# A change to a kernel

A Trainium2 kernel in Tile for eight cores. Each change is traced through the code before it is run; then its result is given, and at the end why.

## The inputs

From the reference program:

~~~python
kernel_name = 'mk_adj_preln_d2_adj_r2_860890'
~~~

The reference program's inputs, by name, type and shape, before any split over the cores:

~~~text
x: bfloat16 [2048, 256]
adj: bfloat16 [2048, 2048]
L0_gnn_W: bfloat16 [256, 256]
L0_gnn_attn_l: bfloat16 [256, 1]
L0_gnn_attn_r: bfloat16 [256, 1]
L1_gnn_W1: bfloat16 [256, 64]
L1_gnn_W2: bfloat16 [64, 64]
L1_gnn_W3: bfloat16 [256, 64]
L1_gnn_U1: bfloat16 [2, 256, 256]
L1_gnn_U2: bfloat16 [2, 256, 256]
L1_gnn_U3: bfloat16 [2, 256, 256]
L1_gnn_gamma: bfloat16 [256]
L1_gnn_beta: bfloat16 [256]
~~~

## The kernel

This version passes the check below.

~~~python
import math
import numpy as np
import concourse.bass as bass
from concourse import mybir
from concourse.masks import make_identity
AF = mybir.ActivationFunctionType
OP = mybir.AluOpType
AX = mybir.AxisListType
ET = mybir.EngineType
bf = mybir.dt.bfloat16
f32 = mybir.dt.float32
N_BIS = 8
RANGE = math.log(20480.0)
W = 258
def input_shard_spec():
    eight = ("core_a", "core_b", "hbm")
    return {"x": (eight, None), "adj": (eight, None)}
def kernel(tc, ins, outs):
    nc = tc.nc
    V, S, G, T = nc.vector, nc.scalar, nc.gpsimd, nc.tensor
    S.preload_act_table_set("natural_log_exp_and_others")
    with (
        tc.sbuf_pool(name="p", bufs=1) as p,
        tc.sbuf_pool(name="w2", bufs=2) as w2,
        tc.psum_pool(name="pb", bufs=1) as pb,
        tc.psum_pool(name="pa", bufs=2) as pa,
    ):
        def mk(shape, dt, name):
            return p.tile(shape, dt, name=name)
        turn = [0]
        def big(shape, dt=f32):
            u = turn[0]
            turn[0] = (u + 1) % 3
            return pb.tile(shape, dt, name="big%d" % u, offset=4096 * u)
        def single(u):
            return [pb.tile([128, 512], f32, name="f%d%d" % (u, k), offset=4096 * u + 2048 * k) for k in range(2)]
        def sm(shape, dt=f32):
            return pa.tile(shape, dt, name="sm")
        as_, aall = mk([128, 4], f32, "as_"), mk([128, 8, 4], f32, "aall")
        hs, hall = mk([128, 2, W], bf, "hs"), mk([128, 8, 2, W], bf, "hall")
        xs, xall = mk([128, 2, W], bf, "xs"), mk([128, 8, 2, W], bf, "xall")
        xas, xaall = mk([128, 2, W], bf, "xas"), mk([128, 8, 2, W], bf, "xaall")
        ks = [mk([64, 256], bf, "ks%d" % s) for s in range(2)]
        kall = [mk([128, 8, 256], bf, "kall%d" % s) for s in range(2)]
        fbs, fball = mk([128, 2, 512], bf, "fbs"), mk([128, 8, 2, 512], bf, "fball")
        css, csall = mk([128, 16], f32, "css"), mk([128, 16], f32, "csall")
        os_, oall = mk([128, 2, 256], bf, "os_"), mk([128, 8, 2, 256], bf, "oall")
        shared = [t[:] for t in (aall, hall, xall, xaall, fball, csall)] + [oall[:, :, 0], oall[:, :, 1]] + [k[0:64] for k in kall]
        with (
            tc.manual_schedule(engines={ET.PE, ET.DVE, ET.Activation, ET.Pool}),
            tc.collective(replica_groups=[list(range(8))], shared_outs=shared, sems=10) as cc,
        ):
            sems = list(cc.sems)
            def gather(dst, src):
                waits.append(send(dst, src))
                wait()
            waits = []
            def wait():
                cc.wait_inc(*waits[0][:2], acquire=[waits[0][2]])
                waits.pop(0)
            def send(dst, src):
                sem = sems.pop(0)
                d = dst.rearrange("p r a b -> p r (a b)") if len(dst.shape) == 4 else dst
                s = src.rearrange("p a b -> p (a b)") if len(src.shape) == 3 else src
                n = cc.remote_dma_broadcast_einops(d, s, remote_sem=sem, repeat="R p f -> S p R f")
                return sem, n, dst
            x = mk([128, 2, 256], bf, "x")
            adj = mk([128, 2, 2048], bf, "adj")
            Ws = mk([128, 2, 256], bf, "Ws")
            alr = mk([128, 2, 2], bf, "alr")
            W1, W3 = mk([128, 2, 64], bf, "W1"), mk([128, 2, 64], bf, "W3")
            Wm2 = mk([64, 64], bf, "Wm2")
            gam, bet = mk([128, 256], bf, "gam"), mk([128, 256], bf, "bet")
            U = [mk([128, 2, 2, 256], bf, "U%d" % k) for k in range(3)]
            ld = nc.sync.dma_start
            ld(out=x[:], in_=ins["x"].rearrange("(t p) d -> p t d", p=128))
            ld(out=Ws[:], in_=ins["L0_gnn_W"].rearrange("(b p) o -> p b o", p=128))
            for k, nm in enumerate(("L0_gnn_attn_l", "L0_gnn_attn_r")):
                ld(out=alr[:, :, k:k + 1], in_=ins[nm].rearrange("(b p) o -> p b o", p=128))
            for t in range(2):
                ld(out=adj[:, t, :], in_=ins["adj"][t * 128:(t + 1) * 128, :])
            ld(out=W1[:], in_=ins["L1_gnn_W1"].rearrange("(b p) o -> p b o", p=128))
            ld(out=Wm2[:], in_=ins["L1_gnn_W2"][:, :])
            ld(out=W3[:], in_=ins["L1_gnn_W3"].rearrange("(b p) o -> p b o", p=128))
            TT = range(2)
            dum = mk([128, 512], bf, "dum")
            V.memset(dum[:], 0.0)
            idf = mk([128, 128], f32, "idf")
            idb = mk([128, 128], bf, "idb")
            idh = mk([128, N_BIS, 128], bf, "idh")
            make_identity(nc, idf[:])
            V.tensor_copy(idb[:], idf[:])
            one = mk([128, 1], bf, "one")
            neg = mk([128, 1], bf, "neg")
            sg = mk([128, 4], bf, "sg")
            kq_ = [mk([128, 4], f32, "kq%d" % k) for k in TT]
            eps = mk([128, 1], f32, "eps")
            mid = mk([128, 1], f32, "mid")
            G.memset(eps[:], 1e-5)
            G.memset(mid[:], -0.5 * RANGE)
            G.memset(one[:], 1.0)
            G.memset(neg[:], -1.0)
            for b in (sg, *kq_, as_):
                G.memset(b[:], 0.0)
            for b in (hs, xs, xas):
                G.memset(b[:, :, 256:258], 1.0)
            qT = [mk([128, 256], bf, "qT%d" % s) for s in range(2)]
            xm1 = mk([128, 2, 256], f32, "xm1")
            G.tensor_scalar(xm1[:], x[:], 1.0, None, OP.subtract)
            G.memset(kall[0][64:128], 0.0)
            G.memset(kall[0][64:65], 1.0)
            for q in qT:
                G.memset(q[64:128], 0.0)
            def warm(k, small=False):
                if k:
                    ps = sm([128, 512]) if small else big([128, 512])
                    for _ in range(k):
                        T.matmul(ps[:], lhsT=dum[:, 0:128], rhs=dum[:], start=True, stop=True)
            fill = []
            post = []
            def slot(k):
                for _ in range(k):
                    if post:
                        post.pop(0)()
                    if fill:
                        fill.pop(0)()
            def flush():
                while fill or post:
                    slot(1)
            WARM = (7, 19, 4, 0, 0, 0, 5, 3)
            warm(WARM[6])
            mv0 = mk([128, 2, 2], f32, "mv0")
            st0 = mk([128, 2, 6], f32, "st0")
            tmp0 = mk([128, 2, 256], f32, "tmp0")
            h0 = mk([128, 2, 256], bf, "h0")
            rs0 = mk([128, 2], f32, "rs0")
            WT = mk([128, 2, 256], bf, "WT")
            Wa = mk([128, 2, 2], bf, "Wa")
            h0T = mk([128, 2, 256], bf, "h0T")
            V.bn_stats(st0[:, 0, :], x[:, 0, :])
            V.bn_stats(st0[:, 1, :], x[:, 1, :])
            V.bn_aggr(mv0[:, 0, :], st0[:, 0, :])
            V.bn_aggr(mv0[:, 1, :], st0[:, 1, :])
            S.activation(rs0[:], mv0[:, :, 1], AF.Ln, bias=eps[:])
            S.activation(rs0[:], rs0[:], AF.Exp, scale=-0.5)
            psw = sm([128, 2, 2, 128], bf)
            for t in range(2):
                for b in range(2):
                    T.transpose(psw[:, b, t, :], Ws[:, t, b * 128:(b + 1) * 128], idb[:])
            warm(WARM[7])
            S.activation(WT[:], psw[:].rearrange("p b t i -> p b (t i)"), AF.Copy)
            for t in range(2):
                V.tensor_scalar(tmp0[:, t, :], x[:, t, :], mv0[:, t, 0:1], 0.0, OP.subtract, OP.max)
            pw = sm([128, 2, 2])
            for b in range(2):
                for o in range(2):
                    T.matmul(pw[:, b, :], lhsT=WT[:, o, b * 128:(b + 1) * 128], rhs=alr[:, o, :], start=o == 0, stop=o == 1)
            S.activation(Wa[:], pw[:], AF.Copy)
            ph0 = sm([128, 2, 2, 128], bf)
            for t in range(2):
                V.tensor_scalar(h0[:, t, :], tmp0[:, t, :], rs0[:, t:t + 1], None, OP.mult)
                for b in range(2):
                    T.transpose(ph0[:, b, t, :], h0[:, t, b * 128:(b + 1) * 128], idb[:])
            V.tensor_copy(h0T[:], ph0[:].rearrange("p b t i -> p b (t i)"))
            pab = big([128, 2, 512])
            pa2 = sm([128, 2])
            ph = big([128, 2, 512])
            for b in range(2):
                T.matmul(pab[:, 1, 0:256], lhsT=Wa[:, b, 1:2].to_broadcast([128, 128]), rhs=h0T[:, b, :], start=b == 0, stop=b == 1)
            for t in range(2):
                for b in range(2):
                    T.matmul(pa2[:, t:t + 1], lhsT=h0T[:, b, t * 128:(t + 1) * 128], rhs=Wa[:, b, 1:2], start=b == 0, stop=b == 1)
            V.tensor_reduce(as_[:, 2:3], pab[:, 1, 0:256], AX.X, OP.max)
            V.tensor_copy(as_[:, 0:2], pa2[:])
            waits.append(send(aall[:], as_[:]))
            for t in range(2):
                for b in range(2):
                    T.matmul(ph[:, t, 0:256], lhsT=h0T[:, b, t * 128:(t + 1) * 128], rhs=Ws[:, b, :], start=b == 0, stop=b == 1)
            V.tensor_copy(hs[:, 0, 0:256], ph[:, 0, 0:256])
            S.activation(hs[:, 1, 0:256], ph[:, 1, 0:256], AF.Copy)
            waits.append(send(hall[:], hs[:]))
            for k in range(3):
                G.dma_start(out=U[k][:], in_=ins["L1_gnn_U%d" % (k + 1)].rearrange("s (b p) o -> p s b o", p=128))
            G.dma_start(out=gam[:], in_=ins["L1_gnn_gamma"][:].partition_broadcast(128))
            G.dma_start(out=bet[:], in_=ins["L1_gnn_beta"][:].partition_broadcast(128))
            wait()
            for b in range(2):
                T.matmul(pab[:, 0, 0:256], lhsT=Wa[:, b, 0:1].to_broadcast([128, 128]), rhs=h0T[:, b, :], start=b == 0, stop=b == 1)
            a1b = mk([128, 256], f32, "a1b")
            S.activation(a1b[:], pab[:, 0, 0:256], AF.Copy)
            adjT = mk([128, 16, 256], bf, "adjT")
            psT = [None, None]
            def adjtr(g, t):
                if t == 0:
                    psT[g] = big([128, 8, 256], bf)
                for k in range(8):
                    j = 8 * g + k
                    T.transpose(psT[g][:, k, t * 128:(t + 1) * 128], adj[:, t, j * 128:(j + 1) * 128], idb[:])
            adjtr(0, 0)
            adjtr(0, 1)
            def adjev(q, eng):
                src = psT[q // 2][:, 4 * (q % 2):4 * (q % 2) + 4, :]
                if eng is V:
                    V.tensor_copy(adjT[:, 4 * q:4 * q + 4, :], src)
                else:
                    S.activation(adjT[:, 4 * q:4 * q + 4, :], src, AF.Copy)
            W1T = mk([64, 2, 128], bf, "W1T")
            W12 = mk([128, 2, 64], bf, "W12")
            psq = sm([64, 2, 128], bf)
            for b in range(2):
                T.transpose(psq[:, b, :], W1[:, b, :], idb[:])
            adjev(0, S)
            S.activation(W1T[:], psq[:], AF.Copy)
            a2x = mk([128, 1], f32, "a2x")
            bj = mk([128, 8, 2], f32, "bj")
            sp = mk([128, 256], f32, "sp")
            rj, F2 = mk([128, 16], f32, "rj"), mk([128, 16], f32, "F2")
            E2 = mk([128, 256], bf, "E2")
            V.tensor_reduce(a2x[:], aall[:, :, 2], AX.X, OP.max)
            V.tensor_scalar(sp[:], a1b[:], a2x[:], 0.0, OP.add, OP.max)
            V.tensor_scalar(bj[:], aall[:, :, 0:2], a2x[:], None, OP.subtract)
            S.activation(E2[:], sp[:], AF.Exp, scale=-0.8)
            bjf = bj[:].rearrange("p a b -> p (a b)")
            S.activation(rj[:], bjf, AF.Exp, scale=0.8)
            S.activation(F2[:], bjf, AF.Exp, scale=0.2)
            t13 = mk([128, 4, 256], bf, "t13")
            for j in (14, 15):
                G.tensor_scalar(t13[:, j - 12, :], E2[:], rj[:, j:j + 1], F2[:, j:j + 1], OP.max, OP.mult)
            wait()
            adjev(1, S)
            adjtr(1, 0)
            adjtr(1, 1)
            warm(WARM[0])
            pwq = sm([128, 2, 64])
            for b in range(2):
                T.matmul(pwq[:, b, :], lhsT=W1T[:, b, :], rhs=Wm2[:], start=True, stop=True)
            pcs = sm([128, 16])
            for j in range(16):
                for t in range(2):
                    T.matmul(pcs[:, j:j + 1], lhsT=adj[:, t, j * 128:(j + 1) * 128], rhs=one[:], start=t == 0, stop=t == 1)
            adjev(2, S)
            adjev(3, S)
            S.activation(W12[:], pwq[:], AF.Copy)
            S.activation(css[:], pcs[:], AF.Copy)
            mu = [mk([128, 16, 2, 66], bf, "mu%d" % t) for t in TT]
            sem = sems.pop(0)
            n = cc.remote_dma_broadcast_einops(csall[:], css[:], remote_sem=sem, rearrange="R p (S f) -> S p (R f)")
            cc.wait_inc(sem, n, acquire=[csall[:]])
            for n in range(N_BIS):
                G.tensor_scalar(idh[:, n, :], idf[:], 2.0 ** -(n + 2), None, OP.mult)
            for b in mu:
                G.memset(b[:, :, :, 64:66], 1.0)
            G.memset(kall[1][64:128], 0.0)
            G.memset(kall[1][64:65], 1.0)
            po = [sm([128, 257]) for t in range(2)]
            t4 = mk([128, 16, 256], bf, "t4")
            t1 = [None] * 4
            def l0a(g):
                if g == 3:
                    t1[g] = t13
                else:
                    t1[g] = w2.tile([128, 4, 256], bf, name="t1")
                for k in range(4 if g < 3 else 2):
                    j = 4 * g + k
                    V.tensor_scalar(t1[g][:, k, :], E2[:], rj[:, j:j + 1], F2[:, j:j + 1], OP.max, OP.mult)
            def l0b(g, a, b):
                V.tensor_tensor(t4[:, 4 * g + a:4 * g + b, :], t1[g][:, a:b, :], adjT[:, 4 * g + a:4 * g + b, :], OP.mult)
            l0a(0)
            for g in range(4):
                if g < 3:
                    l0a(g + 1)
                js = range(4 * g, 4 * g + 4)
                if g < 3:
                    l0b(g, 0, 4)
                    order = [(j, t) for j in js for t in TT]
                else:
                    l0b(g, 0, 2)
                    l0b(g, 2, 4)
                    order = [(j, t) for t in TT for j in js]
                for j, t in order:
                    T.matmul(po[t][:], lhsT=t4[:, j, t * 128:(t + 1) * 128], rhs=hall[:, j // 2, j % 2, 0:257], start=j == 0, stop=j == 15)
            prs = sm([128, 2])
            for t in TT:
                for j in range(16):
                    T.matmul(prs[:, t:t + 1], lhsT=adjT[:, j, t * 128:(t + 1) * 128], rhs=one[:], start=j == 0, stop=j == 15)
            warm(WARM[1])
            x1 = mk([128, 2, 256], f32, "x1")
            rd = mk([128, 2], f32, "rd")
            mv1 = mk([128, 2, 2], f32, "mv1")
            st1 = mk([128, 2, 6], f32, "st1")
            rs1 = mk([128, 2], f32, "rs1")
            xT = mk([128, 2, 256], bf, "xT")
            ez = mk([128, 2, 256], f32, "ez")
            rl = mk([128, 2, 256], f32, "rl")
            for t in TT:
                V.tensor_scalar(rd[:, t:t + 1], po[t][:, 256:257], 1e-9, None, OP.add)
            V.reciprocal(rd[:], rd[:])
            for t in TT:
                S.activation(ez[:, t, :], po[t][:, 0:256], AF.Exp, scale=rd[:, t:t + 1])
            V.scalar_tensor_tensor(rl[:, 1, :], po[1][:, 0:256], rd[:, 1:2], xm1[:, 1, :], OP.mult, OP.add)
            S.activation(rl[:, 0, :], po[0][:, 0:256], AF.Relu, scale=rd[:, 0:1])
            V.scalar_tensor_tensor(ez[:, 0, :], ez[:, 0, :], 1.0, xm1[:, 0, :], OP.min, OP.add)
            V.tensor_tensor(rl[:, 1, :], rl[:, 1, :], xm1[:, 1, :], OP.max)
            V.tensor_tensor(x1[:, 0, :], ez[:, 0, :], rl[:, 0, :], OP.add)
            V.bn_stats(st1[:, 0, :], x1[:, 0, :])
            V.scalar_tensor_tensor(x1[:, 1, :], ez[:, 1, :], 1.0, rl[:, 1, :], OP.min, OP.add)
            V.bn_aggr(mv1[:, 0, :], st1[:, 0, :])
            V.bn_stats(st1[:, 1, :], x1[:, 1, :])
            V.bn_aggr(mv1[:, 1, :], st1[:, 1, :])
            for t in TT:
                S.activation(rs1[:, t:t + 1], mv1[:, t, 1:2], AF.Ln, bias=eps[:])
                S.activation(rs1[:, t:t + 1], rs1[:, t:t + 1], AF.Exp, scale=-0.5)
            for t in TT:
                V.tensor_scalar(ez[:, t, :], x1[:, t, :], mv1[:, t, 0:1], 0.0, OP.subtract, OP.max)
                V.tensor_scalar(xs[:, t, 0:256], ez[:, t, :], rs1[:, t:t + 1], None, OP.mult)
            def xtr(src, dst, t):
                ps = big([128, 2, 128], bf)
                for b in range(2):
                    T.transpose(ps[:, b, :], src[:, t, b * 128:(b + 1) * 128], idb[:])
                if t:
                    V.tensor_copy(dst[:, :, t * 128:(t + 1) * 128], ps[:])
                else:
                    S.activation(dst[:, :, t * 128:(t + 1) * 128], ps[:], AF.Copy)
            def kproj(s, xt, t, pk):
                for b in range(2):
                    T.matmul(pk[:, t, 0:128], lhsT=W3[:, b, :], rhs=xt[:, b, t * 128:(t + 1) * 128], start=b == 0, stop=b == 1)
                if t:
                    V.tensor_copy(ks[s][:, 128:256], pk[:, 1, 0:128])
                else:
                    S.activation(ks[s][:, 0:128], pk[:, 0, 0:128], AF.Copy)
            def qproj(s, xt):
                pq = big([64, 256])
                for b in range(2):
                    T.matmul(pq[:], lhsT=W12[:, b, :], rhs=xt[:, b, :], start=b == 0, stop=b == 1)
                S.activation(qT[s][0:64], pq[:], AF.Copy)
            pk = big([64, 2, 512])
            xtr(xs, xT, 0)
            warm(2, True)
            xtr(xs, xT, 1)
            kproj(0, xT, 0, pk)
            warm(2, True)
            kproj(0, xT, 1, pk)
            qproj(0, xT)
            warm(WARM[2])
            waits.append(send(kall[0][0:64], ks[0][:]))
            waits.append(send(xall[:], xs[:]))
            wait()
            wait()
            rc = mk([128, 2, 2], f32, "rc")
            cs = mk([128, 2], f32, "cs")
            V.tensor_reduce(cs[:], csall[:].rearrange("p (r f) -> p f r", r=8), AX.X, OP.add)
            for t in TT:
                V.tensor_scalar(rc[:, t, 0:1], prs[:, t:t + 1], 1.0, 1e-12, OP.add, OP.max)
                V.tensor_scalar(rc[:, t, 1:2], cs[:, t:t + 1], 1.0, 1e-12, OP.add, OP.max)
            V.reciprocal(rc[:], rc[:])
            x1b = mk([128, 2, 256], f32, "x1b")
            G.tensor_tensor(x1b[:], x1[:], bet[:, None, :].to_broadcast([128, 2, 256]), OP.add)
            eT = mk([128, 2, 16, 128], bf, "eT")
            lg = mk([128, 2, 1024], bf, "lg")
            fm = [mk([128, 16, 128], bf, "mf%d" % t) for t in TT]
            me = [mk([128, 16, 128], bf, "me%d" % t) for t in TT]
            def attend(s, xx, early, finish):
                nm = "a%d" % s
                q = qT[s]
                kf = kall[s][:].rearrange("p r i -> p (r i)")
                nmx = mk([128, 2], bf, nm + "nmx")
                mx = mk([128, 2, 2], f32, nm + "mx")
                nc9 = mk([128, 2], f32, nm + "nc9")
                F = mk([128, 4], f32, nm + "F")
                turn[0] = 0
                def row(t, c):
                    ps = big([128, 1024])
                    for h in range(2):
                        T.matmul(ps[:, h * 512:(h + 1) * 512], lhsT=q[:, t * 128:(t + 1) * 128], rhs=kf[:, c * 1024 + h * 512:c * 1024 + (h + 1) * 512], start=True, stop=True)
                    return ps
                def fold(o, ps):
                    V.tensor_tensor(lg[:, 1, :], lg[:, 0, :], ps[:], OP.max)
                    w = 512
                    while w >= 128:
                        V.tensor_tensor(lg[:, 1, 0:w], lg[:, 1, 0:w], lg[:, 1, w:2 * w], OP.max)
                        w //= 2
                    V.tensor_reduce(o, lg[:, 1, 0:128], AX.X, OP.max, negate=True)
                def ev(c, ps):
                    S.activation(lg[:, c, :], ps[:], AF.Copy)
                def negmax():
                    V.tensor_scalar(nmx[:, 0:1], mx[:, 0, 0:1], mx[:, 0, 1:2], -1.0, OP.max, OP.mult)
                def bcmax(t):
                    ps = sm([128, 128])
                    T.matmul(ps[:], lhsT=nmx[:, t:t + 1].to_broadcast([128, 128]), rhs=idb[:], start=True, stop=True)
                    return ps
                def expT(t, c):
                    ps = big([128, 8, 128])
                    for k in range(8):
                        j = 8 * c + k
                        T.matmul(ps[:, k, :], lhsT=kf[:, j * 128:(j + 1) * 128], rhs=q[:, t * 128:(t + 1) * 128], start=True, stop=True)
                    S.activation(eT[:, t, 8 * c:8 * c + 8, :], ps[:], AF.Exp)
                ps00, ps01, ps10 = row(0, 0), row(0, 1), row(1, 0)
                V.tensor_reduce(mx[:, 0, 0:1], ps00[:], AX.X, OP.max)
                ev(0, ps10)
                ps11 = row(1, 1)
                V.tensor_reduce(mx[:, 0, 1:2], ps01[:], AX.X, OP.max)
                negmax()
                warm(WARM[3 + s], True)
                slot(FILL0[0])
                pn = bcmax(0)
                S.activation(q[64:65, 0:128], pn[64:65, :], AF.Copy)
                expT(0, 0)
                expT(0, 1)
                fold(nmx[:, 1:2], ps11)
                slot(FILL0[1])
                pn = bcmax(1)
                slot(FILL0[2])
                def uni(t, c):
                    V.tensor_scalar(mu[t][:, 8 * c:8 * c + 8, :, 0:64], eT[:, t, 8 * c:8 * c + 8, :].rearrange("p j (h i) -> p j h i", h=2), math.exp(-0.5 * RANGE), None, OP.is_ge)
                def sl(h):
                    return slice(64 * h, 64 * h + 64)
                def fmm(t, h, m, w):
                    for j in range(16):
                        T.matmul(dg[2 * t + h][:, 0:w], lhsT=eT[:, t, j, :], rhs=m[:, j, 0:w], start=j == 0, stop=j == 15)
                def uf(t):
                    for h in TT:
                        fmm(t, h, mu[t][:, :, h, :], 65)
                        if h == 0:
                            S.activation(nc9[:, t:t + 1], dg[2 * t][:, 64:65], AF.Copy, scale=-0.9)
                V.tensor_copy(q[64:65, 128:256], pn[64:65, :])
                uni(0, 0)
                uni(0, 1)
                expT(1, 0)
                expT(1, 1)
                (f0, f1), (k0, k1), (f2, f3) = single(2), single(0), single(1)
                dg = [f0, f1, f2, f3]
                kb = [k0, k1]
                uf(0)
                slot(FILL0[3])
                tbs = [None] * 4
                tbf = [None] * 2
                pend = []
                def upd(i, n):
                    t, h = i // 2, i % 2
                    junk = w2.tile([128, 64], f32, name="junk")
                    V.tensor_tensor_reduce(junk[sl(h)], dg[i][sl(h), 0:64], idf[sl(h), sl(h)], 1.0, 0.0, OP.mult, OP.add, F[sl(h), i:i + 1])
                    ident = idh[:, n - 1, sl(h)]
                    o = kb[h][:, t * 64:t * 64 + 64]
                    if n > 1:
                        lk = kq_[(n - 1) % 2][:, i:i + 1].bitcast(bf)[:, 1:2]
                        T.matmul(o, lhsT=lk.to_broadcast([128, 128]), rhs=idb[:, sl(h)], start=True, stop=False)
                    if n == N_BIS:
                        T.matmul(o, lhsT=neg[:].to_broadcast([128, 128]), rhs=ident, start=False, stop=False)
                    S.activation(sg[sl(h), i:i + 1], F[sl(h), i:i + 1], AF.Sign, bias=nc9[sl(h), t:t + 1])
                    drain()
                    T.matmul(o, lhsT=sg[:, i:i + 1].to_broadcast([128, 128]), rhs=ident, start=n == 1, stop=True)
                    if n < N_BIS:
                        tbs[i] = w2.tile([128, 64], bf, name="tb%d" % i)
                        d = tbs[i][:]
                    else:
                        if h == 0:
                            tbf[t] = w2.tile([128, 128], bf, name="tbf%d" % t)
                        d = tbf[t][:, sl(h)]
                    def tail():
                        S.activation(d, o, AF.Exp, scale=RANGE, bias=mid[:])
                        if n < N_BIS:
                            k = kq_[n % 2]
                            S.activation(k[sl(h), i:i + 1], sg[sl(h), i:i + 1], AF.Identity, scale=2.0 ** -(n + 1), bias=kq_[1 - n % 2][sl(h), i:i + 1] if n > 1 else 0.0)
                    pend.append(tail)
                def drain():
                    while pend:
                        pend.pop(0)()
                def mask(i, n):
                    t, h = i // 2, i % 2
                    m = w2.tile([128, 16, 64], bf, name="m%d" % i)
                    V.tensor_tensor(m[:], eT[:, t, :, sl(h)], tbs[i][:, None, :].to_broadcast([128, 16, 64]), OP.is_ge)
                    fmm(t, h, m, 64)
                uni(1, 0)
                upd(0, 1)
                upd(1, 1)
                drain()
                uni(1, 1)
                uf(1)
                for n in range(2, N_BIS + 1):
                    if s == 0 and n == 7:
                        flush()
                        wait()
                        step2_fills()
                    mask(0, n)
                    if n == 2:
                        upd(2, 1)
                    upd(3, n - 1)
                    slot(FILL(n, 0))
                    mask(1, n)
                    upd(0, n)
                    slot(FILL(n, 1))
                    mask(2, n)
                    upd(1, n)
                    slot(FILL(n, 2))
                    mask(3, n)
                    upd(2, n)
                    slot(FILL(n, 3))
                ap = [None, None]
                def fmask(t, a, b):
                    V.tensor_tensor(fm[t][:, a:b, :], eT[:, t, a:b, :], tbf[t][:, None, :].to_broadcast([128, b - a, 128]), OP.is_ge)
                def fmul(t, a, b):
                    V.tensor_tensor(me[t][:, a:b, :], fm[t][:, a:b, :], eT[:, t, a:b, :], OP.mult)
                    if a == 0:
                        ap[t] = big([128, 257])
                    for j in range(a, b):
                        T.matmul(ap[t][:], lhsT=me[t][:, j, :], rhs=xx[:, j // 2, j % 2, 0:257], start=j == 0, stop=j == 15)
                fmask(0, 0, 8)
                upd(3, N_BIS)
                drain()
                slot(2) if s == 0 else flush()
                fmul(0, 0, 8)
                fmask(0, 8, 16)
                slot(1)
                fmul(0, 8, 16)
                fmask(1, 0, 12)
                slot(1)
                early(ap, 0)
                fmul(1, 0, 8)
                early(ap, 1)
                fmul(1, 8, 12)
                early(ap, 2)
                fmask(1, 12, 16)
                early(ap, 3)
                fmul(1, 12, 16)
                finish(ap)
            ZA = mk([128, 2, 256], f32, "ZA")
            ee = mk([128, 2, 512], f32, "ee")
            xfT = mk([128, 2, 256], bf, "xfT")
            st = {}
            def smooth0(b, j):
                if j == 0:
                    st["ps"] = sm([128, 256])
                ps = st["ps"]
                if j < 16:
                    T.matmul(ps[:], lhsT=xall[:, j // 2, j % 2, b * 128:(b + 1) * 128], rhs=adjT[:, j, :], start=j == 0, stop=False)
                else:
                    T.matmul(ps[:], lhsT=idb[:], rhs=xT[:, b, :], start=False, stop=True)
                    post.append(lambda: S.activation(xfT[:, b, :], ps[:], AF.Copy))
            def uprod(t):
                ps = sm([128, 512])
                for k in TT:
                    for b in TT:
                        T.matmul(ps[:, k * 256:(k + 1) * 256], lhsT=xfT[:, b, t * 128:(t + 1) * 128], rhs=U[k][:, 1, b, :], start=b == 0, stop=b == 1)
                def ev(k):
                    S.activation(fbs[:, t, k * 256:(k + 1) * 256], ps[:, k * 256:(k + 1) * 256], AF.Copy, scale=rc[:, t, k:k + 1])
                    if t and k:
                        waits.append(send(fball[:], fbs[:]))
                for k in TT:
                    post.append(lambda k=k: ev(k))
            def smooth1(t, j):
                if j == 0:
                    st["ps"] = sm([128, 512])
                ps = st["ps"]
                if j < 16:
                    T.matmul(ps[:], lhsT=adjT[:, j, t * 128:(t + 1) * 128], rhs=fball[:, j // 2, j % 2, :], start=j == 0, stop=False)
                elif j < 18:
                    for b in TT:
                        k = j - 16
                        T.matmul(ps[:, k * 256:(k + 1) * 256], lhsT=xfT[:, b, t * 128:(t + 1) * 128], rhs=U[k][:, 0, b, :], start=False, stop=False)
                else:
                    T.matmul(ps[:], lhsT=idb[:], rhs=fbs[:, t, :], start=False, stop=True)
                    def ev(k):
                        c = slice(k * 256, (k + 1) * 256)
                        S.activation(ee[:, t, c], ps[:, c], AF.Copy, scale=rc[:, t, k:k + 1])
                        G.tensor_tensor(ZA[:, t, :], ZA[:, t, :], ee[:, t, c], OP.add)
                    for k in TT:
                        post.append(lambda k=k: ev(k))
            def skip():
                pass
            def z0(t):
                ps = big([128, 256])
                T.matmul(ps[:], lhsT=idb[:], rhs=xs[:, t, 0:256], start=True, stop=False)
                for b in TT:
                    T.matmul(ps[:], lhsT=xaT[:, b, t * 128:(t + 1) * 128], rhs=U[2][:, 0, b, :], start=False, stop=b == 1)
                S.activation(ZA[:, t, :], ps[:], AF.Copy)
            def vstep(t):
                ps = sm([128, 256])
                for b in range(2):
                    T.matmul(ps[:], lhsT=xaT[:, b, t * 128:(t + 1) * 128], rhs=U[2][:, 1, b, :], start=b == 0, stop=b == 1)
                S.activation(xas[:, t, 0:256], ps[:], AF.Copy)
            rr = mk([128, 2], f32, "rr")
            xaT = mk([128, 2, 256], bf, "xaT")
            dgr = mk([128, 2, 128], bf, "dgr")
            def xnorm(ap, t):
                V.reciprocal(rr[:, t:t + 1], ap[t][:, 256:257])
                S.activation(xas[:, t, 0:256], ap[t][:, 0:256], AF.Copy)
                V.tensor_scalar(dgr[:, t, :], idb[:], rr[:, t:t + 1], None, OP.mult)
                ps = big([128, 2, 128])
                for b in range(2):
                    T.matmul(ps[:, b, :], lhsT=xas[:, t, b * 128:(b + 1) * 128], rhs=dgr[:, t, :], start=True, stop=True)
                if t:
                    V.tensor_copy(xaT[:, :, 128:256], ps[:])
                else:
                    S.activation(xaT[:, :, 0:128], ps[:], AF.Copy)
            def early0(ap, k):
                if k == 1:
                    xnorm(ap, 0)
            GAP = (3, 2, 0, 3)
            def finish0(ap):
                pk = big([64, 2, 512])
                kproj(1, xaT, 0, pk)
                slot(GAP[0])
                xnorm(ap, 1)
                slot(GAP[1])
                kproj(1, xaT, 1, pk)
                qproj(1, xaT)
            FILL, FILL0 = lambda n, k: 2 if n < 5 else 1, (3, 3, 3, 4)
            fill.extend(lambda b=b, j=j: smooth0(b, j) for b in TT for j in range(17))
            fill.append(skip)
            fill.extend(lambda t=t: uprod(t) for t in TT)
            fill.append(skip)
            def step2_fills():
                fill.extend(lambda t=t, j=j: smooth1(t, j) for t in TT for j in range(19))
            attend(0, xall, early0, finish0)
            waits.append(send(kall[1][0:64], ks[1][:]))
            for t in TT:
                vstep(t)
            waits.append(send(xaall[:], xas[:]))
            for t in TT:
                z0(t)
            wait()
            wait()
            slot(GAP[3])
            FILL, FILL0 = lambda n, k: 1, (5, 3, 3, 3)
            mv = mk([128, 2, 2], f32, "mv2")
            stt = mk([128, 2, 6], f32, "st2")
            rs = mk([128, 2], f32, "rs2")
            nm2 = mk([128, 1], f32, "nm2")
            def zstat(ap, t, k):
                if k == 0:
                    V.reciprocal(rr[:, t:t + 1], ap[t][:, 256:257])
                if k == 1:
                    V.scalar_tensor_tensor(ZA[:, t, :], ap[t][:, 0:256], rr[:, t:t + 1], ZA[:, t, :], OP.mult, OP.add)
                if k == 2:
                    V.bn_stats(stt[:, t, :], ZA[:, t, :])
                if k == 3:
                    V.bn_aggr(mv[:, t, :], stt[:, t, :])
                    S.activation(rs[:, t:t + 1], mv[:, t, 1:2], AF.Ln, bias=eps[:])
                    S.activation(rs[:, t:t + 1], rs[:, t:t + 1], AF.Exp, scale=-0.5)
            def early1(ap, k):
                zstat(ap, 0, k)
                if k == 3:
                    G.tensor_scalar(nm2[:], mv[:, 0, 0:1], rs[:, 0:1], -1.0, OP.mult, OP.mult)
                    S.activation(ez[:, 0, :], ZA[:, 0, :], AF.Identity, scale=rs[:, 0:1], bias=nm2[:])
                    G.tensor_tensor(ez[:, 0, :], ez[:, 0, :], gam[:], OP.mult)
                    G.tensor_tensor(os_[:, 0, :], ez[:, 0, :], x1b[:, 0, :], OP.add)
                    waits.append(send(oall[:, :, 0], os_[:, 0]))
            def finish1(ap):
                for k in range(4):
                    zstat(ap, 1, k)
                V.scalar_tensor_tensor(ez[:, 1, :], ZA[:, 1, :], mv[:, 1, 0:1], gam[:], OP.subtract, OP.mult)
                V.scalar_tensor_tensor(os_[:, 1, :], ez[:, 1, :], rs[:, 1:2], x1b[:, 1, :], OP.mult, OP.add)
            attend(1, xaall, early1, finish1)
            waits.append(send(oall[:, :, 1], os_[:, 1]))
            wait()
            wait()
        ov = outs[0].rearrange("(r t p) d -> p r t d", p=128, t=2)
        for t, eng in enumerate((nc.sync, nc.scalar)):
            eng.dma_start(out=ov[:, :, t], in_=oall[:, :, t])
~~~

## The check

Each version is built for the chip and then run in the instruction-level simulator with its race detector on. The run must end, and the outputs must be finite and agree with the reference within bounds. A version can fail by a data race, a semaphore race, a deadlock, NaN or inf, wrong values, a read of memory that it has not written, or a refusal by the build. The simulator fills memory that was never written with NaN and refuses most reads of bytes that still belong to an earlier tile. Tile gives a tile its slot at its first write; tiles of one tag take their slots in the order in which the code first writes them, while other ready work may be reordered; a deadlock over slots is found when the kernel is built.

## Change 1, to the kernel above

~~~diff
--- before.py
+++ after.py
@@ -45,10 +45,10 @@
         fbs, fball = mk([128, 2, 512], bf, "fbs"), mk([128, 8, 2, 512], bf, "fball")
         css, csall = mk([128, 16], f32, "css"), mk([128, 16], f32, "csall")
         os_, oall = mk([128, 2, 256], bf, "os_"), mk([128, 8, 2, 256], bf, "oall")
-        shared = [t[:] for t in (aall, hall, xall, xaall, fball, csall)] + [oall[:, :, 0], oall[:, :, 1]] + [k[0:64] for k in kall]
+        shared = [t[:] for t in (aall, hall, xall, xaall, csall)] + [fball[:, :, 0], fball[:, :, 1], oall[:, :, 0], oall[:, :, 1]] + [k[0:64] for k in kall]
         with (
             tc.manual_schedule(engines={ET.PE, ET.DVE, ET.Activation, ET.Pool}),
-            tc.collective(replica_groups=[list(range(8))], shared_outs=shared, sems=10) as cc,
+            tc.collective(replica_groups=[list(range(8))], shared_outs=shared, sems=11) as cc,
         ):
             sems = list(cc.sems)
             def gather(dst, src):
@@ -477,8 +477,9 @@
                 uni(1, 1)
                 uf(1)
                 for n in range(2, N_BIS + 1):
-                    if s == 0 and n == 7:
+                    if s == 0 and n == 6:
                         flush()
+                        wait()
                         wait()
                         step2_fills()
                     mask(0, n)
@@ -543,8 +544,8 @@
                         T.matmul(ps[:, k * 256:(k + 1) * 256], lhsT=xfT[:, b, t * 128:(t + 1) * 128], rhs=U[k][:, 1, b, :], start=b == 0, stop=b == 1)
                 def ev(k):
                     S.activation(fbs[:, t, k * 256:(k + 1) * 256], ps[:, k * 256:(k + 1) * 256], AF.Copy, scale=rc[:, t, k:k + 1])
-                    if t and k:
-                        waits.append(send(fball[:], fbs[:]))
+                    if k:
+                        waits.append(send(fball[:, :, t], fbs[:, t]))
                 for k in TT:
                     post.append(lambda k=k: ev(k))
             def smooth1(t, j):
@@ -552,7 +553,8 @@
                     st["ps"] = sm([128, 512])
                 ps = st["ps"]
                 if j < 16:
-                    T.matmul(ps[:], lhsT=adjT[:, j, t * 128:(t + 1) * 128], rhs=fball[:, j // 2, j % 2, :], start=j == 0, stop=False)
+                    u, r = j // 8, j % 8
+                    T.matmul(ps[:], lhsT=adjT[:, 2 * r + u, t * 128:(t + 1) * 128], rhs=fball[:, r, u, :], start=j == 0, stop=False)
                 elif j < 18:
                     for b in TT:
                         k = j - 16
@@ -604,7 +606,7 @@
                 slot(GAP[1])
                 kproj(1, xaT, 1, pk)
                 qproj(1, xaT)
-            FILL, FILL0 = lambda n, k: 2 if n < 5 else 1, (3, 3, 3, 4)
+            FILL, FILL0 = lambda n, k: 2 if n < 4 else 1, (5, 4, 4, 8)
             fill.extend(lambda b=b, j=j: smooth0(b, j) for b in TT for j in range(17))
             fill.append(skip)
             fill.extend(lambda t=t: uprod(t) for t in TT)
@@ -621,7 +623,7 @@
             wait()
             wait()
             slot(GAP[3])
-            FILL, FILL0 = lambda n, k: 1, (5, 3, 3, 3)
+            FILL, FILL0 = lambda n, k: 1, (4, 3, 2, 3)
             mv = mk([128, 2, 2], f32, "mv2")
             stt = mk([128, 2, 6], f32, "st2")
             rs = mk([128, 2], f32, "rs2")
~~~

### Trace

1. The hunks in order.
 - `shared`: `fball` is replaced by `fball[:, :, 0]` and `fball[:, :, 1]`; `sems` goes from 10 to 11.
 - `attend`: the flush, the wait and `step2_fills()` move from n == 7 to n == 6, with a second `wait()`.
 - `uprod.ev`: one send per t, `send(fball[:, :, t], fbs[:, t])`.
 - `smooth1`: the order over j becomes u = j // 8, r = j % 8, reading `adjT[:, 2 * r + u, ...]` and `fball[:, r, u, :]`.
 - First `FILL, FILL0`: two fills per slot only for n < 4; FILL0 becomes (5, 4, 4, 8).
 - Second `FILL0`: (4, 3, 2, 3).
 The slot counts decide when tag `sm` tiles, `fbs`, `ee` and `ZA` are touched.

2. Semaphores. The sends are aall, hall, csall (popped directly), kall[0], xall, two of fball, kall[1], xaall and two of oall, which makes 11. `sems=11` provides exactly that, and `shared` has 5 + 4 + 2 = 11 entries. The count closes.

3. Shapes of the new send. `fball[:, :, t]` is [128, 8, 512], three dims, so `d = dst`. `fbs[:, t]` is [128, 512], two dims, so `s = src`. Under "R p f -> S p R f", R is 8 and f is 512. This has the same form as `send(oall[:, :, 0], os_[:, 0])`, with 512 for 256. The two sends write disjoint columns of `fball`, each with its own semaphore.

4. Are both sends issued before the two waits at n == 6? There are 34 `smooth0` fills, a skip, two `uprod` and a skip, 38 in all.
 Slots before n == 6: 5 + 4 + 4 + 8 = 21, then 8 for n = 2, 8 for n = 3, 4 for n = 4 and 4 for n = 5, which is 45.
 Iteration 36 runs `uprod(0)`. Iteration 37 runs its ev(0) and then `uprod(1)`. Iteration 38 runs ev(1) of t = 0, which sends half 0. Iterations 39 and 40 run the evs of t = 1, the second sending half 1.
 `flush()` would finish any remainder in any case. `waits` then holds exactly the two entries, in send order, and two `wait()` calls empty it. The suspicion of a mismatched wait closes here.

5. Does `ev(0)` of t = 1 write bytes that the first send is reading? It writes `fbs[:, 1, 0:256]`, while the send reads `fbs[:, 0]`. They are disjoint.

6. `smooth1` indices. At j = 0: r = 0, u = 0, adjT block 0. At j = 7: r = 7, u = 0, block 14. At j = 8: r = 0, u = 1, block 1. At j = 15: r = 7, u = 1, block 15. Blocks 2r + u visit 0..15 once each, paired with `fball[:, r, u]`. `start=j == 0` still falls on the first matmul in the bank, which is what the Trainium skill's PSUM page asks of an accumulation group. Only the order of the sum changes.

7. The `sm` slots (two) in attend(0). The five `smooth0(0, ...)` fills open one tile, `bcmax(0)` takes the other, and `bcmax(1)` takes the latter again after `S.activation(q[64:65, 0:128], pn[64:65, :], AF.Copy)`. With FILL0 = (5, 4, 4, 8), fills 0..12 come before `uf(0)`. `slot(8)` then runs fills 13..20, so `smooth0(1, 0)`, fill 17, opens a tile. By then `V.tensor_copy(q[64:65, 128:256], pn[64:65, :])` has been written into the program, so the tile of `bcmax(1)` can be released. No cycle is found.

8. Now the fills of step two, 38 entries: `smooth1(0, 0..18)` are fills 0..18 and `smooth1(1, 0..18)` are fills 19..37. `flush()` has left `fill` and `post` empty, so iteration m runs fill m − 1, and `slot` pops one post before one fill.
 Slots from n == 6: FILL gives 1, four per n, for n = 6, 7 and 8, so 12. At the end of attend(0), `slot(2) if s == 0`, `slot(1)` and `slot(1)` bring it to 16. In `finish0`, `slot(GAP[0])` adds 3, to 19, and `slot(GAP[1])` adds 2, to 21.

9. What do those iterations do? Iteration 19, the last of `slot(GAP[0])`, runs fill 18, `smooth1(0, 18)`. Its else branch posts ev(0) and ev(1). Iteration 20 pops ev(0) and iteration 21 pops ev(1), both inside `slot(GAP[1])`. Each ev runs
 `S.activation(ee[:, t, c], ps[:, c], AF.Copy, scale=rc[:, t, k:k + 1])` and
 `G.tensor_tensor(ZA[:, t, :], ZA[:, t, :], ee[:, t, c], OP.add)`.
 Who has written `ZA[:, 0, :]` by then?

10. The writers of `ZA` are the ev above, `z0` with `S.activation(ZA[:, t, :], ps[:], AF.Copy)`, and `zstat` at k == 1, which belongs to attend(1). No memset covers it: the Pool loops clear `sg`, `kq_`, `as_`, `mu`, `qT`, `kall` and the ones columns. `z0(t)` is called after `attend(0, xall, early0, finish0)` returns, behind `vstep` and the xaall send. `finish0` is the last call in attend(0). So the first Pool add on `ZA[:, 0, :]` comes before its initialising write in program order, and it reads bytes that nothing has written.

11. Cross-check against the earlier timing. With the step starting at n == 7, the slots were 8 + 2 + 1 + 1 + 3 + 2 = 17 before `z0`, so only fills 0..16 had run and no ev was posted. The three of `slot(GAP[3])` then ran fills 17 and 18 and popped ev(0) on iteration 20, behind `z0`. The four extra slots from starting at n == 6 are what carry ev over `z0`. The dependency tracker cannot put `z0` first, since it orders by the order in which the accesses are written.

12. Consequence. The Pool add takes never-written bytes, which the simulator fills with NaN. Even if that passed, `z0(0)` would later overwrite `ZA[:, 0, :]` whole, dropping both smoothing terms for row tile 0 and leaving finite wrong values. The first event is the read.

13. Remaining places. `vstep(0)` needs an `sm` tile while `smooth1(1)` holds one; the other is released after ev(1), which is earlier on ACT, so this closes. After `slot(GAP[3])`, 24 iterations are done and 14 fills remain. attend(1) gives 4 + 3 + 2 + 3 = 12, then one per slot, and its `flush()` ends the list before `early1` reads `ZA`. The evs of t = 1 fall behind `z0(1)`.

14. Weighing. The semaphore count, the split broadcast and the reordered sum hold. The fault at `G.tensor_tensor(ZA[:, t, :], ZA[:, t, :], ...)` is certain on every schedule, because it is in program order. It is met first as a read of unwritten `ZA`. NaN on the way is the second reading, and wrong values in row tile 0 would be the outcome if the read itself went unreported. The forecast is a failure by a read of memory never written.

Verdict before the run: it reads memory that it has not written, or goes out of bounds (chance of passing: 3 in 100).

### Result

The version read memory that it had not written, or went out of bounds.

~~~text
concourse.bass_interp.WorkerFailure: Worker process crashed during simulation: 1 (exit code 1), 2 (exit code 1), 3 (exit code 1), 4 (exit code 1), 5 (exit code 1), 8 (exit code 1)
Worker 1 raised RuntimeError: Attempt to read data for sbuf tensor ZA_576 (id: 92) accessed memory that's uninitialized
(The other workers' errors are in this exception's `raised`, and on stderr.)
~~~

## Trying a fix

Steps 8 to 10 found it: the uninitialized sbuf tensor ZA_576 is `ZA`, read by the Pool add that iterations 20 and 21 pop before `z0`. At most 19 iterations may precede `z0`; `GAP` can move the last two behind it without undoing the earlier start.

~~~diff
--- before.py
+++ after.py
@@ -598,5 +598,5 @@
                 if k == 1:
                     xnorm(ap, 0)
-            GAP = (3, 2, 0, 3)
+            GAP = (3, 0, 0, 5)
             def finish0(ap):
                 pk = big([64, 2, 512])
~~~

Before `z0`, 12 + 4 + 3 = 19 iterations run; the last only posts the evs, which `slot(GAP[3])` pops behind `z0`. The total of 24 stays. A hidden fault in the split broadcast remains possible but unlikely. Chance of passing: 91 in 100.

The patched version passed the check.

The pass confirms the count: 19 iterations stand before `z0`, and both `ev` of row tile 0 run behind it, in `slot(GAP[3])`. The patch cures the fault; it was not run on a chip. It gives up the two iterations that filled the gap between `xnorm(ap, 1)` and `kproj(1, xaT, 1, pk)`. The margin is zero: one more slot before `z0` brings the fault back, unless the adds into `ZA` become later fills of their own.

## Why change 1 failed

A buffer that deferred work accumulates into must be initialised earlier in program order, and here the number of slot iterations that run before `z0` decides that order; it follows from where the step starts as well as from the slot counts. The passing kernel was protected because only 17 iterations ran before `z0`, so no `ev` was even posted.

A chip would be harmed too (not run): by the code, `z0(0)` overwrites `ZA[:, 0, :]` and discards both smoothing terms of row tile 0.

The trace in hindsight. The forecast was right, by the real cause. Steps 8 to 10 decided it. The recount confirms them, as well as the 45 earlier iterations of step 4 and the 17 of step 11.

Step 10 is false in a side remark, where it counts `mu` among the buffers that the Pool loops clear. Of `mu`, they only set columns 64:66 to 1.0. The conclusion about `ZA` stands.

Step 13 is false in a detail: `flush()` does not end the list in attend(1). After 36 iterations the last two fills run on iterations 37 and 38 and the last two `ev` on 39 and 40, all at n == 2, so `flush()` finds nothing left. The patched version keeps the total of 24 up to `slot(GAP[3])`, so this holds there too.

Step 12's second fault, the overwrite by `z0(0)`, is absent from the patched version, where every add of `ev` into `ZA` runs after `z0`. That version keeps the split broadcast, the semaphores and the sum order, so its pass closes steps 2 to 7 in the simulator.

To carry over. When a change starts a queue of deferred work earlier or alters how many items each slot drains, recount which item runs before each later initialising write of a buffer the queue accumulates into.
